# A change to a kernel

A Trainium2 kernel in Tile for eight cores. Each change is traced through the code before it is run; then its result is given, and at the end why.

## The inputs

From the reference program:

~~~python
kernel_name = 'mk_hybrid_d1_jaxref_r8_a8eea0'
~~~

The reference program's inputs, by name, type and shape, before any split over the cores:

~~~text
L0_attn_a_x: bfloat16 [1, 2048, 128]
L0_attn_a_Wq: bfloat16 [128, 128]
L0_attn_a_bq: bfloat16 [128]
L0_attn_a_Wk: bfloat16 [128, 8]
L0_attn_a_bk: bfloat16 [8]
L0_attn_a_Wv: bfloat16 [128, 8]
L0_attn_a_bv: bfloat16 [8]
L0_attn_a_Wo: bfloat16 [128, 128]
L0_attn_a_bo: bfloat16 [128]
L0_attn_b_W_toP: bfloat16 [128, 64]
L0_attn_b_W_U: bfloat16 [128, 64, 4]
L0_attn_b_W_F: bfloat16 [128, 64]
L0_attn_b_W_V: bfloat16 [64, 4]
L0_attn_b_W_lam: bfloat16 [64, 64]
L0_attn_b_B_mat: bfloat16 [64, 64]
L0_attn_b_C_mat: bfloat16 [64, 64]
L0_attn_b_W_fromP: bfloat16 [64, 128]
L0_ffn_sim_matrix: bfloat16 [128, 16]
L0_ffn_gates: bfloat16 [16]
L0_ffn_q_proj: bfloat16 [16, 128, 128]
L0_ffn_k_proj: bfloat16 [16, 128, 128]
L0_ffn_v_proj: bfloat16 [16, 128, 128]
L0_ffn_o_proj: bfloat16 [16, 128, 128]
~~~

## The kernel

This version passes the check below. Parts that the changes do not touch are left out, as marked.

~~~python
import numpy as np
import ml_dtypes
import concourse.bass as bass
import concourse.tile as tile
from concourse import mybir
from concourse.kernels.custom_comms.mesh import tile_mesh_allgather_device
F32 = mybir.dt.float32
F32R = mybir.dt.float32r
F16 = mybir.dt.float16
BF = mybir.dt.bfloat16
ALU = mybir.AluOpType
ACTF = mybir.ActivationFunctionType
AX = mybir.AxisListType
GROUPS = [list(range(8))]
T, D, NB = 2048, 128, 16
E = 16
def input_shard_spec():
    return {}
def _tables():
# ... lines 20 to 36 left out
    tri64 = (k % 64 <= q).astype(np.float32)
# ... lines 38 to 46 left out
    dims = [list(d) for d in ap.ap]
# ... lines 48 to 50 left out
def bc(ap, shape):
    return ap.to_broadcast(list(shape))
def exact(tc, I, out, tabs):
    nc = tc.nc
    V, S, PE, SP = nc.vector, nc.scalar, nc.tensor, nc.sync
    cf_d, csz_d, mk_d = tabs
    from contextlib import ExitStack
    with ExitStack() as es:
        cp = es.enter_context(tc.sbuf_pool(name="x_const", bufs=1))
        wk = es.enter_context(tc.sbuf_pool(name="x_work", bufs=1))
# ... lines 61 to 77 left out
        SP.dma_start(out=tri[:], in_=mk_d[:, 0, 7, :])
        V.tensor_copy(out=trf[:], in_=tri[:])
# ... lines 80 to 82 left out
        V.tensor_scalar(out=band[:, 15, :], in0=ops[:, 0:128], scalar1=0.5, scalar2=-3.0e38, op0=ALU.is_lt, op1=ALU.mult)
# ... lines 84 to 87 left out
        V.tensor_reduce(out=ind[:], in_=idf[:].rearrange("p (h d) -> p h d", d=8), axis=AX.X, op=ALU.add)
        def sqrt_inv(o, v, bias, scale=1.0):
# ... lines 90 to 108 left out
        def softmax_av(qT, KT, Vv, width, scale, b):
            for j in range(4):
                PE.matmul(ops[:, j * 512:(j + 1) * 512], lhsT=qT, rhs=KT[:, j * 512:(j + 1) * 512], start=True, stop=True)
            P = wk.tile([128, NB, 128], F32, name="x_P")
# ... lines 113 to 134 left out
        def mm(lhsT, rhs, n, rows=128):
# ... lines 136 to 138 left out
        with ExitStack() as st:
# ... lines 140 to 169 left out
            with tc.For_i(0, NB, 1) as b:
# ... lines 171 to 174 left out
                with tc.For_i(0, 16, 1) as h:
                    qh = wk.tile([128, 128], F32, name="x_qh")
                    V.tensor_scalar(out=qh[:], in0=qT[:], scalar1=ind[:, bass.ds(h, 1)], scalar2=None, op0=ALU.mult)
                    o = softmax_av(qh[:], KTa, Va, 8, float(1.0 / np.sqrt(8.0)), b)
                    V.tensor_copy(out=ob[:, bass.ds(h * 8, 8)], in_=o[:, 0:8])
                oT = tr(ob[:], "x_oT")
                y = wk.tile([128, 128], F32, name="x_y")
                V.tensor_tensor(out=y[:], in0=mm(oT[:], W[:, 144:272], 128), in1=bi[:, 144:272], op=ALU.add)
                V.tensor_tensor(out=X[:, bass.ds(b, 1), :], in0=X[:, bass.ds(b, 1), :], in1=y[:].unsqueeze(1), op=ALU.add)
        def ffn():
            with ExitStack() as st:
                fp = st.enter_context(tc.sbuf_pool(name="x_ffn", bufs=1))
                Wf = {}
                for nm in "qkvo":
                    Wf[nm] = fp.tile([128, E, 128], F32, name="x_W" + nm)
                    b_ = wk.tile([128, E, 128], BF, name="xb_p", tag="xb", bufs=2)
                    SP.dma_start(out=b_[:], in_=I["ffn_%s_proj" % nm][:, :, :].rearrange("e c h -> c e h"))
                    V.tensor_copy(out=Wf[nm][:], in_=b_[:])
                simb = fp.tile([128, E], BF, name="x_simb")
                gb = fp.tile([128, E], BF, name="x_gb")
                SP.dma_start(out=simb[:], in_=I["ffn_sim_matrix"][:, :])
                SP.dma_start(out=gb[:], in_=bc(I["ffn_gates"][:].unsqueeze(0), (128, E)))
                simf = fp.tile([128, E], F32, name="x_simf")
                sq = fp.tile([128, E], F32, name="x_sq")
                sg = fp.tile([128, E], F32, name="x_sg")
                ones = fp.tile([128, 128], F32, name="x_ones")
                V.memset(ones[:], 1.0)
                V.tensor_copy(out=simf[:], in_=simb[:])
                V.tensor_tensor(out=sq[:], in0=simf[:], in1=simf[:], op=ALU.mult)
                sqrt_inv(sq[:], mm(ones[:], sq[:], E), c[:, 1:2])
                V.tensor_tensor(out=simf[:], in0=simf[:], in1=sq[:], op=ALU.mult)
                S.activation(out=sg[:], in_=gb[:], func=ACTF.Exp, scale=-1.0)
                V.tensor_scalar(out=sg[:], in0=sg[:], scalar1=1.0, scalar2=None, op0=ALU.add)
# ... lines 208 to 211 left out
                RWf = fp.tile([128, NB, E], F32, name="x_RWf")
                with tc.For_i(0, NB, 1) as b:
# ... lines 214 to 217 left out
                    V.tensor_reduce(out=ri[:, 0:1], in_=xq[:], axis=AX.X, op=ALU.add)
                    sqrt_inv(ri[:, 0:1], ri[:, 0:1], c[:, 1:2])
                    lg = wk.tile([128, E], F32, name="x_lg")
                    V.scalar_tensor_tensor(out=lg[:], in0=mm(xnT[:], simf[:], E), scalar=ri[:, 0:1], in1=sg[:], op0=ALU.mult, op1=ALU.subtract)
# ... lines 222 to 226 left out
                    ex = wk.tile([128, E], F32, name="x_ex")
                    S.activation(out=ex[:], in_=lg[:], func=ACTF.Exp, bias=ri[:, 1:2])
                    tm = wk.tile([128, E], F32, name="x_tm")
# ... lines 230 to 232 left out
                    rw = wk.tile([128, E], F32, name="x_rw")
                    V.scalar_tensor_tensor(out=rw[:], in0=tm[:], scalar=ri[:, 2:3], in1=ex[:], op0=ALU.mult, op1=ALU.add, accum_out=ri[:, 3:4])
                    V.reciprocal(out=ri[:, 3:4], in_=ri[:, 3:4])
                    V.tensor_scalar(out=rw[:], in0=rw[:], scalar1=ri[:, 3:4], scalar2=None, op0=ALU.mult)
                    V.tensor_copy(out=RWf[:, bass.ds(b, 1), :], in_=rw[:].unsqueeze(1))
                    acc = wk.tile([128, 3, 128], F32, name="x_acc")
                    V.memset(acc[:], 0.0)
                    for e in range(E):
                        p = pp.tile([128, 512], F32, name="x_p3", tag="W")
                        for i, nm in enumerate("qkv"):
                            PE.matmul(p[:, i * 128:(i + 1) * 128], lhsT=xnT[:], rhs=Wf[nm][:, e, :], start=True, stop=True)
                        V.scalar_tensor_tensor(out=acc[:].rearrange("p a b -> p (a b)"), in0=p[:, 0:384], scalar=rw[:, e:e + 1],
                                               in1=acc[:].rearrange("p a b -> p (a b)"), op0=ALU.mult, op1=ALU.add)
                    for i, dst in ((0, QTf), (1, KTf)):
                        t = tr(acc[:, i, :], "x_tqk%d" % i)
                        V.tensor_copy(out=dst[:, bass.ds(b * 128, 128)], in_=t[:])
                    V.tensor_copy(out=Vf[:, bass.ds(b, 1), :], in_=acc[:, 2:3, :])
                with tc.For_i(0, NB, 1) as b:
                    qT = wk.tile([128, 128], F32, name="x_qT2")
                    V.tensor_copy(out=qT[:], in_=QTf[:, bass.ds(b * 128, 128)])
                    o = softmax_av(qT[:], KTf, Vf, 128, float(1.0 / np.sqrt(128.0)), b)
                    oT = tr(o[:], "x_oT2")
                    rw = wk.tile([128, 1, E], F32, name="x_rw2")
                    V.tensor_copy(out=rw[:], in_=RWf[:, bass.ds(b, 1), :])
                    y = wk.tile([128, 128], F32, name="x_y2")
                    V.tensor_copy(out=y[:].unsqueeze(1), in_=X[:, bass.ds(b, 1), :])
                    for e in range(E):
                        V.scalar_tensor_tensor(out=y[:], in0=mm(oT[:], Wf["o"][:, e, :], 128), scalar=rw[:, 0, e:e + 1], in1=y[:],
                                               op0=ALU.mult, op1=ALU.add)
                    V.tensor_copy(out=X[:, bass.ds(b, 1), :], in_=y[:].unsqueeze(1))
        ffn()
        with ExitStack() as st:
            sp_ = st.enter_context(tc.sbuf_pool(name="x_ssm", bufs=1))
            def ld(src, shape, name):
                t = sp_.tile(list(shape), F32, name="x_" + name)
                b_ = wk.tile(list(shape), BF, name="xb_" + name, tag="xb", bufs=2)
                SP.dma_start(out=b_[:], in_=src)
                V.tensor_copy(out=t[:], in_=b_[:])
                return t
            Wt = ld(I["attn_b_W_toP"][:, :], (128, 64), "toP")
            WF = ld(I["attn_b_W_F"][:, :], (128, 64), "WF")
            U = ld(I["attn_b_W_U"][:, :, :].rearrange("d p a -> d (p a)"), (128, 256), "U")
            Vv = ld(bc(I["attn_b_W_V"][:, :].flatten().unsqueeze(0), (128, 256)), (128, 256), "WV")
            lamW = ld(I["attn_b_W_lam"][:, :], (64, 64), "lamW")
            Bm = ld(I["attn_b_B_mat"][:, :], (64, 64), "Bm")
            Cm = ld(I["attn_b_C_mat"][:, :], (64, 64), "Cm")
            fP = ld(I["attn_b_W_fromP"][:, :], (64, 128), "fP")
            V.tensor_tensor(out=U[:], in0=U[:], in1=Vv[:], op=ALU.mult)
            us = sp_.tile([128, 64], F32, name="x_us")
            V.tensor_reduce(out=us[:], in_=U[:].rearrange("d (p a) -> d p a", a=4), axis=AX.X, op=ALU.add)
            V.tensor_tensor(out=Wt[:], in0=Wt[:], in1=us[:], op=ALU.add)
            car = sp_.tile([64, 1], F32, name="x_car")
            V.memset(car[:], 0.0)
            def sigm(src, name):
                g = wk.tile([64, 128], F32, name=name)
                V.tensor_scalar(out=g[:], in0=src, scalar1=-80.0, scalar2=None, op0=ALU.max)
                S.activation(out=g[:], in_=g[:], func=ACTF.Exp, scale=-1.0)
                V.tensor_scalar(out=g[:], in0=g[:], scalar1=1.0, scalar2=None, op0=ALU.add)
                V.reciprocal(out=g[:], in_=g[:])
                return g
            with tc.For_i(0, NB, 1) as b:
# ... lines 294 to 299 left out
                V.tensor_tensor_scan(out=s[:], data0=lam[:], data1=mm(Bm[:], t[:], 128, 64), initial=car[:], op0=ALU.mult, op1=ALU.add)
                V.tensor_copy(out=car[:], in_=s[:, 127:128])
                V.tensor_tensor(out=t[:], in0=mm(Cm[:], s[:], 128, 64), in1=t[:], op=ALU.add)
                y = wk.tile([128, 128], F32, name="x_y3")
                V.tensor_tensor(out=y[:], in0=mm(t[:], fP[:], 128), in1=xb[:], op=ALU.add)
                V.tensor_copy(out=X[:, bass.ds(b, 1), :], in_=y[:].unsqueeze(1))
        ffn()
        Xb = cp.tile([128, NB, 128], BF, name="x_Xb")
        V.tensor_copy(out=Xb[:], in_=X[:])
        SP.dma_start(out=out[0, :, :].rearrange("(b p) c -> p b c", p=128), in_=Xb[:])
def kernel(tc, ins, outs):
    nc = tc.nc
    V, S, G, PE, SP = nc.vector, nc.scalar, nc.gpsimd, nc.tensor, nc.sync
    out = outs[0]
    I = {k.replace("L0_", ""): v for k, v in ins.items()}
# ... lines 315 to 320 left out
    gp = tc.sbuf_pool(name="good", bufs=1)
# ... lines 322 to 324 left out
    with es:
        cp = es.enter_context(tc.sbuf_pool(name="const", bufs=1))
        wk = es.enter_context(tc.sbuf_pool(name="work", bufs=2))
        one = es.enter_context(tc.sbuf_pool(name="one", bufs=1))
        msA = es.enter_context(ExitStack())
        msA.enter_context(tc.manual_schedule(engines={mybir.EngineType.SP, mybir.EngineType.DVE, mybir.EngineType.PE, mybir.EngineType.Activation, mybir.EngineType.Pool}))
        xsrc = I["attn_a_x"][0, :, :].rearrange("(b p) c -> p b c", p=128)
# ... lines 332 to 335 left out
        bia = cp.tile([128, 356], BF, name="bia")
        csz = cp.tile([128, 24, 8], F32, name="csz")
        identf_t = cp.tile([128, 128], F32, name="identf")
        S.preload_act_table_set("natural_log_exp_and_others")
        S.dma_start(out=cb[:], in_=cb_d[:, :])
        S.dma_start(out=Wraw[:, 20:148], in_=I["attn_a_Wq"][:, :])
        S.dma_start(out=Wraw[:, 0:8], in_=I["attn_a_Wk"][:, :])
        for i in range(4):
            (SP if i < 3 else S).dma_start(out=x_sb[:, 4 * i:4 * i + 4, :], in_=xsrc[:, 4 * i:4 * i + 4, :])
        SP.dma_start(out=Wraw[:, 12:20], in_=I["attn_a_Wv"][:, :])
        for nm, a, b in (("attn_a_bk", 0, 8), ("attn_a_bv", 12, 20), ("attn_a_bq", 20, 148)):
# ... lines 347 to 352 stand in the diff
        for k in range(2):
            SP.dma_start(out=xo[:, k:k + 1, :], in_=xsrc[:, bass.ds(offs[k], 1), :])
        identf = identf_t[:]
        cenf = cp.tile([128, 128], F32, name="cenf")
        ident = cb[:, 0:128]
# ... lines 358 to 364 stand in the diff
        W64 = cp.tile([64, 64 + 64 + 64 + 128], BF, name="W64")
        hot = cp.tile([128, 16], F32, name="hot")
        lamB = cp.tile([128, 128], BF, name="lamB")
        G.memset(lamB[:], 0.0)
        mask = cp.tile([128, 2, 8, 128], BF, name="mask")
        Wp = {}
        for nm in ("q", "k", "v", "o"):
            Wp[nm] = cp.tile([128, E, 128], BF, name="Wp_" + nm)
        def warmer(pool, tag="warm"):
            w = pool.tile([128, 512], F32, name="warm", tag=tag)
            def run(n):
                for _ in range(n):
                    PE.matmul(w[:], lhsT=ident, rhs=x_sb[:, 0:4, :].rearrange("p a b -> p (a b)"), start=True, stop=True)
            return run
        eps = cp.tile([128, 4], F32, name="eps")
        ones_b = cp.tile([128, 128], BF, name="ones_b")
        ones_f = cp.tile([128, 128], F32, name="ones_f")
        QTOK = cp.tile([128, 16, 64], BF, name="QTOK")
        KZ = cp.tile([128, 25, 64], BF, name="KZ")
# ... lines 384 to 390 stand in the diff
        V.memset(eps[:, 3:4], 1.0)
        V.memset(ones_b[:], 1.0)
        V.memset(ones_f[:], 1.0)
        V.memset(KZ[:], 0.0)
        V.memset(QTOK[:, :, 48:64], 0.0)
# ... lines 396 to 409 stand in the diff
        for i in range(4):
            xT_ps = pO.tile([128, 1024], BF, name="xT_ps%d" % i, tag="o%d" % i)
            for j in range(4):
                PE.transpose(xT_ps[:, j * 128:(j + 1) * 128], x_sb[:, 4 * i + j, :], ident)
            if i == 2:
                S.copy(out=Wc[:], in_=Wc_ps[:, 0:212])
                S.copy(out=Wcf[:], in_=Wc_ps[:, 0:212])
                G.tensor_tensor(out=Wl[:], in0=Wcf[:], in1=Wc[:], op=ALU.subtract)
            S.copy(out=xT[:, 4 * i:4 * i + 4, :], in_=xT_ps[:, 0:512].rearrange("p (b c) -> p b c", c=128))
            if i == 1:
                pidP = nc.partition_id(engines=[ET.PE])
                wr3 = Wc_ps[:, 148:212].rearrange("p (h d) -> p h d", d=4)
                for dst, src in ((Wc_ps[:, 0:8], Wraw[:, 0:8]), (Wc_ps[:, 8:10], Wraw[:, 2:4]), (Wc_ps[:, 10:12], Wraw[:, 0:2]),
                                 (Wc_ps[:, 12:148], Wraw[:, 12:148]), (wr3[:, :, 0:2], wq3[:, :, 2:4]), (wr3[:, :, 2:4], wq3[:, :, 0:2])):
# ... lines 424 to 428 left out
        rz = cp.tile([128, 24], F32, name="rz")
        V.tensor_tensor(out=d1[:], in0=st[:, :, 1], in1=st[:, :, 4], op=ALU.subtract)
        V.tensor_tensor(out=d2[:], in0=st[:, :, 2], in1=st[:, :, 5], op=ALU.add)
        V.scalar_tensor_tensor(out=d1[:], in0=d1[:], scalar=32.0, in1=d1[:], op0=ALU.mult, op1=ALU.mult)
        V.tensor_tensor(out=d2[:], in0=d2[:], in1=d1[:], op=ALU.add)
# ... lines 434 to 440 stand in the diff
            for z in zs:
                b = 7 - z if z < 8 else z - 8
                PE.matmul(kv3[:, z, 0:20], lhsT=xT[:, b, :], rhs=W[:, 0:20], start=(z == 8 and W is Wc), stop=(W is Wl), skip_group_check=True)
        xTo = cp.tile([128, 2, 128], BF, name="xTo")
        for k in range(2):
            V.tensor_copy(out=xTo[:, k:k + 1, :], in_=xT[:, bass.ds(offs[k], 1), :])
        rso = cp.tile([128, 2], F32, name="rso")
        cso = cp.tile([128, 2, 8], F32, name="cso")
        bq3 = bia[:, 20:148].rearrange("p (h d) -> p h d", d=8)
        br3 = bia[:, 148:212].rearrange("p (h d) -> p h d", d=4)
        for dst, src in ((bia[:, 8:10], bia[:, 2:4]), (bia[:, 10:12], bia[:, 0:2]),
                         (br3[:, :, 0:2], bq3[:, :, 2:4]), (br3[:, :, 2:4], bq3[:, :, 0:2])):
            G.tensor_copy(out=dst, in_=src)
        q_ps = pO.tile([128, 512], F32, name="q_ps", tag="o1")
        for k in range(2):
            PE.matmul(q_ps[:, k * 192:(k + 1) * 192], lhsT=xTo[:, k, :], rhs=Wc[:, 20:212], start=True, stop=False)
# ... lines 457 to 466 stand in the diff
        qt = cp.tile([128, 2, 2, 16, 4], F32, name="qt")
        kr = cp.tile([128, 24, 2, 4], F32, name="kr")
        Vw = cp.tile([128, 17, 34], F32R, name="Vw")
        Vd = cp.tile([128, 2, 34], F32R, name="Vd")
        q0 = qn[:, :, 0:128].rearrange("p k (h d) -> p k h d", d=8)
        qr0 = qn[:, :, 128:192].rearrange("p k (h d) -> p k h d", d=4)
        def qsb(k):
# ... lines 474 to 486 stand in the diff
            V.tensor_copy(out=KZ[:, a:b, c:c + 16].rearrange("p s (r d) -> p s r d", d=8),
                          in_=bc(kv[:, a:b, 0:8].unsqueeze(2), (128, b - a, 2, 8)))
        for a, b, c in zr:
            V.tensor_tensor(out=KZ[:, a:b, c + 16:c + 24], in0=kv[:, a:b, 0:8], in1=KZ[:, a:b, c:c + 8], op=ALU.subtract)
        V.tensor_tensor(out=q0[:, :, :, 0:4], in0=qt[:, 0], in1=qt[:, 1], op=ALU.add)
        for k in range(2):
# ... lines 493 to 503 stand in the diff
        G.tensor_copy(out=Vw[:], in_=VZ[:, bass.ds(7 - pid, 17), :])
# ... lines 505 to 530 stand in the diff
        SP.dma_start(out=WtF[:, 64:128], in_=I["attn_b_W_F"][:, :])
        for k in range(2):
            SP.dma_start(out=lamB[64 * k:64 * k + 64, 64 * k:64 * k + 64], in_=I["attn_b_W_lam"][:, :])
        for k in range(2):
            SP.dma_start(out=hot[64 * k:64 * k + 64, :], in_=bc(cf_d[bass.ds(offs[k], 1), 0:16], (64, 16)))
        SP.dma_start(out=W64[:, 64:128], in_=I["attn_b_B_mat"][:, :])
        SP.dma_start(out=W64[:, 128:192], in_=I["attn_b_C_mat"][:, :])
        SP.dma_start(out=W64[:, 192:320], in_=I["attn_b_W_fromP"][:, :])
        SP.dma_start(out=Wo[:], in_=I["attn_a_Wo"][:, :])
# ... lines 540 to 573 stand in the diff
        WuF = cp.tile([128, 128], F32, name="WuF")
        Wtf = cp.tile([128, 128], F32, name="Wtf")
        WCF = cp.tile([128, 128], F32, name="WCF")
        lamF = cp.tile([128, 128], F32, name="lamF")
        sel = cp.tile([128, 2, 64], F32, name="sel")
        WT = cp.tile([64, 192], F32, name="WT")
        Wof = cp.tile([128, 128], F32, name="Wof")
        xob = cp.tile([128, 2, 128], F32, name="xob")
        identh_t = cp.tile([128, 128], F16, name="identh")
        identh = identh_t[:]
        big = cp.tile([128, 2, 8], F32, name="big")
        G.memset(big[:], 3.0e38)
        rwT = cp.tile([128, 256], BF, name="rwT")
        G.memset(rwT[:], 0.0)
# ... lines 588 to 616 stand in the diff
                V.tensor_copy(out=W64f[:, 64:320], in_=W64[:, 64:320])
                V.tensor_copy(out=lamF[:], in_=lamB[:])
                V.tensor_copy(out=WuF[:, 64:128], in_=WtF[:, 64:128])
# ... lines 620 to 634 stand in the diff
            (S.copy if c % 2 else V.tensor_copy)(out=oS[:, c * 512:(c + 1) * 512], in_=O_t[c][0:34, :])
        LA = cp.tile([128, 34], F32, name="LA")
        lA = LA[:, 0:32].rearrange("p (h k) -> p h k", k=2)
        rl = cp.tile([128, 16, 2], F32, name="rl")
        oM = cp.tile([128, 16, 2, 8], F32, name="oM")
        oN = cp.tile([128, 2, 16, 8], F32, name="oN")
# ... lines 641 to 648 stand in the diff
            hs = slice(8 * i, 8 * i + 8)
            V.reciprocal(out=rl[:, hs], in_=ot4[:, :, :, 16])
# ... lines 651 to 657 stand in the diff
            PE.transpose(oT_ps[:, 0:128], oN[:, k].rearrange("p a b -> p (a b)"), identf)
            S.copy(out=oT[:, k * 128:(k + 1) * 128], in_=oT_ps[:, 0:128])
# ... lines 660 to 666 stand in the diff
        msA.close()
        psA.close()
        ENG = {mybir.EngineType.DVE, mybir.EngineType.PE, mybir.EngineType.Activation}
        def stats(xin, l2):
            s6 = wk.tile([128, 2, 6], F32, name="s6")
            mv = wk.tile([128, 2, 2], F32, name="mv")
# ... lines 673 to 679 left out
            if l2:
                lnw = wk.tile([128, 2], F32, name="lnw")
                riv = wk.tile([128, 2], F32, name="riv")
                S.activation(out=lnw[:], in_=mv[:, :, 1], func=ACTF.Ln, scale=128.0, bias=eps[:, 2:3])
            S.activation(out=lnv[:], in_=mv[:, :, 1], func=ACTF.Ln, bias=eps[:, 0:1])
            if l2:
                S.activation(out=riv[:], in_=lnw[:], func=ACTF.Exp, scale=-0.5)
            S.activation(out=rs[:], in_=lnv[:], func=ACTF.Exp, scale=-0.5)
            return rs, riv, mv
        def ffn(xin, xout, L, M, li, after=None):
            st_ = ExitStack()
            with st_:
                st_.enter_context(tc.manual_schedule(engines=ENG))
                pp = st_.enter_context(tc.psum_pool(name="ffn_ps%d" % li, bufs=1, reuse_waits="tile"))
                warm_up = warmer(pp)
                xrT = wk.tile([128, 256], F32, name="xrT")
                for k in range(2):
                    sl = slice(k * 128, (k + 1) * 128)
                    xr_ps = pp.tile([128, 512], F32, name="xr_ps%d" % k, tag="b%d" % k)
                    PE.transpose(xr_ps[:, 0:128], xin[:, k, :], identf)
                    S.copy(out=xrT[:, sl], in_=xr_ps[:, 0:128])
                warm_up(1)
                lg_ps = pp.tile([128, 512], F32, name="lg_ps", tag="b2")
                for k in range(2):
                    PE.matmul(lg_ps[:, k * 16:(k + 1) * 16], lhsT=xrT[:, k * 128:(k + 1) * 128], rhs=simc[:], start=True, stop=True)
                if li == 1:
                    wt_ps = pp.tile([128, 512], F32, name="wt_ps", tag="rb", bufs=4)
                    PE.transpose(wt_ps[0:64, 0:128], Weff[:], identf)
                    PE.transpose(wt_ps[0:64, 128:192], W64f[:, 128:192], identf[0:64, 0:64])
                warm_up(2 if li == 1 else 6)
                rs, riv, mv = stats(xin, True)
                if li == 1:
                    S.copy(out=WT[:], in_=wt_ps[0:64, 0:192])
                    wf_ps = pp.tile([128, 512], F32, name="wf_ps", tag="rb", bufs=4)
# ... lines 714 to 717 left out
                    warm_up(3)
# ... lines 719 to 729 left out
                for k in range(2):
                    S.activation(out=ex[:, k, :], in_=lg[:, k, :], func=ACTF.Exp, bias=npm[:, k:k + 1])
                if li == 1:
                    S.copy(out=WuF[:, 0:64], in_=wf_ps[:, 0:64])
                    S.copy(out=Wtf[:], in_=wf_ps[:, 64:192])
                    S.copy(out=WCF[:], in_=wf_ps[:, 192:320])
# ... lines 736 to 746 left out
                for k in range(2):
                    V.scalar_tensor_tensor(out=val[:, k, :], in0=tm[:, k, :], scalar=ia[:, k:k + 1], in1=pe_[:, k, :],
                                           op0=ALU.mult, op1=ALU.add, accum_out=sm[:, k:k + 1])
                V.reciprocal(out=sm[:], in_=sm[:])
                rw = wk.tile([128, 2, 16], BF, name="rw")
                V.tensor_tensor(out=rw[:], in0=val[:], in1=bc(sm[:].unsqueeze(2), (128, 2, 16)), op=ALU.mult)
                rt_ps = pp.tile([128, 1024], BF, name="rt_ps", tag="b0")
                for k in range(2):
                    PE.transpose(rt_ps[0:16, k * 128:(k + 1) * 128], rw[:, k, :], ident)
# ... lines 756 to 759 left out
                for k in range(2):
                    G.tensor_scalar(out=xn[:, k, :], in0=xin[:, k, :], scalar1=mv[:, k, 0:1], scalar2=rs[:, k:k + 1], op0=ALU.subtract, op1=ALU.mult)
                for k in range(2):
                    PE.transpose(xt_ps[:, k * 128:(k + 1) * 128], xn[:, k, :], identh)
                S.copy(out=xtb[:], in_=xt_ps[:, 0:256])
                RW = wk.tile([128, E, 256], F16, name="RW", bufs=1)
                xs = wk.tile([128, E, 256], F16, name="xs", bufs=1)
# ... lines 767 to 772 left out
                Kall = wk.tile([128, 8, 256], F16, name="Kall", bufs=1)
                Vall = wk.tile([128, 8, 2, 128], F16, name="Vall", bufs=1)
                rbs = {}
                def spread(g):
                    rb = pp.tile([128, 512], F32, name="rb", tag="rb", bufs=4)
                    for j in range(2):
                        PE.matmul(rb[:, j * 256:(j + 1) * 256], lhsT=bc(ident[:, 2 * g + j:2 * g + j + 1], (128, 128)), rhs=rwT[:],
                                  start=True, stop=True)
                    rbs[g] = rb[:].rearrange("p (a b) -> p a b", b=256)
                def keep(g):
                    S.copy(out=RW[:, 2 * g:2 * g + 2, :], in_=rbs[g])
                def scale(g, direct=False, eng=V):
                    gs = slice(2 * g, 2 * g + 2)
                    eng.tensor_tensor(out=xs[:, gs, :], in0=rbs[g] if direct else RW[:, gs, :],
                                      in1=bc(xtb[:].unsqueeze(1), (128, 2, 256)), op=ALU.mult)
                done = []
                def kproj(g):
                    for e in (2 * g, 2 * g + 1):
                        PE.matmul(k_ps[:, 0:256], lhsT=Wp["k"][:, e, :], rhs=xs[:, e, :], start=not done, stop=len(done) == 15)
                        done.append(e)
# ... lines 793 to 796 left out
                scale(0)
                scale(1, eng=G)
                scale(3, True)
                scale(2)
# ... lines 801 to 807 left out
                scale(6, True)
                scale(7, True)
                scale(4)
                scale(5)
                for g in (3, 2, 1, 6, 7, 4, 5):
                    kproj(g)
                S.copy(out=kst[:], in_=k_ps[:, 0:256])
                tile_mesh_allgather_device(tc, Kall[:], kst[:], "R p f -> S p R f", replica_groups=GROUPS, stream="k")
                for e in range(E):
                    for k in range(2):
                        PE.matmul(v_ps[:, k * 128:(k + 1) * 128], lhsT=xs[:, e, k * 128:(k + 1) * 128], rhs=Wp["v"][:, e, :],
                                  start=(e == 0 and k == 0), stop=(e == E - 1), skip_group_check=True)
                V.tensor_copy(out=vst[:], in_=v_ps[:, 0:256].rearrange("p (a b) -> p a b", b=128))
                for g in (6, 7):
                    S.copy(out=RW[:, 2 * g:2 * g + 2, :], in_=rbs[g])
                tile_mesh_allgather_device(tc, Vall[:], vst[:], "R p b f -> S p R b f", replica_groups=GROUPS, stream="v")
                for e in range(E):
                    PE.matmul(q_ps[:, 0:256], lhsT=Wp["q"][:, e, :], rhs=xs[:, e, :], start=(e == 0), stop=(e == E - 1))
                S.copy(out=qst[:], in_=q_ps[:, 0:256])
            st_ = ExitStack()
            with st_:
                st_.enter_context(tc.manual_schedule(engines=ENG))
                pp = st_.enter_context(tc.psum_pool(name="ffa_ps%d" % li, bufs=1, reuse_waits="tile"))
                PA = wk.tile([128, 8, 256], BF, name="PA", bufs=1)
                PB = wk.tile([128, 8, 128], BF, name="PB", bufs=1)
# ... lines 833 to 897 left out
        with st_:
            st_.enter_context(tc.manual_schedule(engines=ENG))
            pp = st_.enter_context(tc.psum_pool(name="ssm_ps", bufs=1, reuse_waits="tile"))
            rs, _, mv = stats(x2, False)
            xn = wk.tile([128, 2, 128], F32, name="xnb")
            warm_up = warmer(pp)
# ... lines 904 to 981 left out
        SP.dma_start(out=ov[:, 0:8, :], in_=fin[:, :, 0, :])
        S.dma_start(out=ov[:, 8:16, :], in_=hi)
        with tc.psum_pool(name="cnt_ps", bufs=1) as pp:
# ... lines 985 to 993 left out
~~~

## The check

Each version is built for the chip and then run in the instruction-level simulator with its race detector on. The run must end, and the outputs must be finite and agree with the reference within bounds. A version can fail by a data race, a semaphore race, a deadlock, NaN or inf, wrong values, a read of memory that it has not written, or a refusal by the build. The simulator fills memory that was never written with NaN and refuses most reads of bytes that still belong to an earlier tile. Tile gives a tile its slot at its first write; tiles of one tag take their slots in the order in which the code first writes them, while other ready work may be reordered; a deadlock over slots is found when the kernel is built.

## Change 1, to the kernel above

~~~diff
--- before.py
+++ after.py
@@ -347,6 +347,8 @@
             SP.dma_start(out=bia[:, a:b], in_=bc(I[nm][:].unsqueeze(0), (128, b - a)))
         SP.dma_start(out=csz[:], in_=csz_d[:, :, :])
         SP.dma_start(out=identf_t[:], in_=cf_d[:, :])
+        sim = cp.tile([128, E], BF, name="sim")
+        SP.dma_start(out=sim[:], in_=I["ffn_sim_matrix"][:, :])
         ET = mybir.EngineType
         pid = nc.partition_id(engines=[ET.SP, ET.DVE, ET.Pool])
         offs = (pid, 15 - pid)
@@ -358,7 +360,6 @@
         cen = cb[:, 128:256]
         tri64 = cb[:, 256:384]
         Wo = cp.tile([128, 128], BF, name="Wo")
-        sim = cp.tile([128, E], BF, name="sim")
         WU = cp.tile([128, 64, 4], BF, name="WU")
         WV = cp.tile([128, 256], BF, name="WV")
         WtF = cp.tile([128, 128], BF, name="WtF")
@@ -384,7 +385,6 @@
         VZ = cp.tile([128, 24, 34], F32R, name="VZ")
         KT = cp.tile([128, 9, 128], BF, name="KT")
         QT = cp.tile([128, 2048], BF, name="QT")
-        QT2 = cp.tile([128, 2048], BF, name="QT2")
         V.memset(eps[:, 0:1], 1e-5)
         V.memset(eps[:, 1:2], 1e-12)
         V.memset(eps[:, 2:3], 1e-17)
@@ -396,14 +396,13 @@
         G.memset(VZ[:].bitcast(F32), 0.0)
         G.tensor_copy(out=VZ[:, 0:8, 16:17], in_=bc(ones_f[:, 0:1].unsqueeze(1), (128, 8, 1)))
         G.tensor_copy(out=VZ[:, 8:24, 33:34], in_=bc(ones_f[:, 0:1].unsqueeze(1), (128, 16, 1)))
-        G.memset(QT[64:128], 0.0)
         wq3 = Wraw[:, 20:148].rearrange("p (h d) -> p h d", d=8)
         psA = es.enter_context(ExitStack())
-        pS = psA.enter_context(tc.psum_pool(name="pS", bufs=3))
+        pS = psA.enter_context(tc.psum_pool(name="pS", bufs=2))
         pO = psA.enter_context(tc.psum_pool(name="pO", bufs=1))
         xT = cp.tile([128, NB, 128], BF, name="xT")
         st = cp.tile([128, NB, 6], F32, name="st")
-        Wc_ps = pS.tile([128, 512], F32, name="Wc_ps", tag="S")
+        Wc_ps = pS.tile([128, 1024], F32, name="Wc_ps", tag="S")
         Wc = cp.tile([128, 212], BF, name="Wc")
         Wl = cp.tile([128, 212], BF, name="Wl")
         Wcf = cp.tile([128, 212], F32, name="Wcf")
@@ -434,7 +433,7 @@
         S.activation(out=d1[:], in_=d2[:], func=ACTF.Ln, scale=1.0 / 128.0, bias=eps[:, 0:1])
         S.activation(out=rz[:, 8:24], in_=d1[:], func=ACTF.Exp, scale=-0.5)
         S.activation(out=rz[:, 0:8], in_=rev(d1[:, 0:8]), func=ACTF.Exp, scale=-0.5)
-        kv_ps = pS.tile([128, 512], F32, name="kv_ps", tag="S")
+        kv_ps = pS.tile([128, 1024], F32, name="kv_ps", tag="S")
         kv3 = kv_ps[:, 0:480].rearrange("p (b c) -> p b c", c=20)
         first = list(range(8, 20)) + list(range(8))
         for zs, W in ((first, Wc), (first, Wl), (range(20, 24), Wc), (range(20, 24), Wl)):
@@ -457,10 +456,18 @@
             PE.matmul(q_ps[:, k * 192:(k + 1) * 192], lhsT=xTo[:, k, :], rhs=Wl[:, 20:212], start=False, stop=True)
         for k in range(2):
             G.tensor_copy(out=cso[:, k:k + 1, :], in_=csz[:, bass.ds(offs[k] + 8, 1), :])
+        simf = cp.tile([128, E], F32, name="simf")
+        sim2 = cp.tile([128, E], F32, name="sim2")
+        simn = cp.tile([128, E], F32, name="simn")
+        simc = cp.tile([128, E], F32, name="simc")
+        G.tensor_copy(out=simf[:], in_=sim[:])
+        G.tensor_tensor(out=sim2[:], in0=simf[:], in1=simf[:], op=ALU.mult)
         for k in range(2):
             G.tensor_copy(out=rso[:, k:k + 1], in_=rz[:, bass.ds(offs[k] + 8, 1)])
         warm_up = warmer(pO, "o2")
-        warm_up(6)
+        ss_ps = pO.tile([128, 512], F32, name="ss_ps", tag="o3")
+        PE.matmul(ss_ps[:, 0:E], lhsT=ones_f[:], rhs=sim2[:], start=True, stop=True)
+        warm_up(7)
         kv = cp.tile([128, 24, 12], F32, name="kv")
         vz = cp.tile([128, 24, 8], F32, name="vz")
         qn = cp.tile([128, 2, 192], F32, name="qn")
@@ -474,13 +481,15 @@
             V.scalar_tensor_tensor(out=qn[:, k, :], in0=q_ps[:, k * 192:(k + 1) * 192], scalar=rso[:, k:k + 1], in1=bia[:, 20:212], op0=ALU.mult, op1=ALU.add)
         V.tensor_tensor(out=kv[:], in0=kv3[:, :, 0:12], in1=bc(rz[:].unsqueeze(2), (128, 24, 12)), op=ALU.mult)
         S.copy(out=vz[:], in_=kv3[:, :, 12:20])
+        S.activation(out=sim2[:], in_=ss_ps[:, 0:E], func=ACTF.Ln, bias=eps[:, 1:2])
+        S.activation(out=sim2[:], in_=sim2[:], func=ACTF.Exp, scale=-0.5)
+        V.tensor_tensor(out=kv[:], in0=kv[:], in1=bc(bia[:, 0:12].unsqueeze(1), (128, 24, 12)), op=ALU.add)
         qsb(0)
-        V.tensor_tensor(out=kv[:], in0=kv[:], in1=bc(bia[:, 0:12].unsqueeze(1), (128, 24, 12)), op=ALU.add)
-        qsb(1)
         V.tensor_tensor(out=kr[:, :, 0, :], in0=kv[:, :, 0:4], in1=csz[:, :, 0:4], op=ALU.mult)
         V.tensor_tensor(out=kr[:, :, 1, :], in0=kv[:, :, 8:12], in1=csz[:, :, 4:8], op=ALU.mult)
+        qsb(1)
+        V.tensor_tensor(out=kv[:, :, 0:4], in0=kr[:, :, 0, :], in1=kr[:, :, 1, :], op=ALU.add)
         V.tensor_tensor(out=qt[:, 0], in0=q0[:, :, :, 0:4], in1=bc(cso[:, :, 0:4].unsqueeze(2), (128, 2, 16, 4)), op=ALU.mult)
-        V.tensor_tensor(out=kv[:, :, 0:4], in0=kr[:, :, 0, :], in1=kr[:, :, 1, :], op=ALU.add)
         V.tensor_tensor(out=qt[:, 1], in0=qr0, in1=bc(cso[:, :, 4:8].unsqueeze(2), (128, 2, 16, 4)), op=ALU.mult)
         zr = ((0, 8, 0), (8, 24, 24))
         for a, b, c in zr:
@@ -493,11 +502,16 @@
             c = 24 * k
             V.tensor_copy(out=QTOK[:, :, c:c + 8], in_=q0[:, k])
             S.copy(out=QTOK[:, :, c + 16:c + 24], in_=q0[:, k])
+        PE.matmul(ss_ps[:, 64:64 + E], lhsT=cenf[:], rhs=simn[:], start=True, stop=True)
+        V.tensor_copy(out=simc[:], in_=ss_ps[:, 64:64 + E])
+        kx = cp.tile([64, 64], BF, name="kx")
         for k in range(2):
             c = 24 * k
             V.tensor_tensor(out=QTOK[:, :, c + 8:c + 16], in0=q0[:, k], in1=QTOK[:, :, c:c + 8], op=ALU.subtract)
         G.tensor_tensor(out=vz[:], in0=vz[:], in1=bc(rz[:].unsqueeze(2), (128, 24, 8)), op=ALU.mult)
         G.tensor_tensor(out=vz[:], in0=vz[:], in1=bc(bia[:, 12:20].unsqueeze(1), (128, 24, 8)), op=ALU.add)
+        G.tensor_tensor(out=simn[:], in0=simf[:], in1=sim2[:], op=ALU.mult)
+        G.tensor_scalar(out=cenf[:], in0=identf, scalar1=-1.0 / 128.0, scalar2=None, op0=ALU.add)
         for a, b, c in ((0, 8, 0), (8, 24, 17)):
             G.tensor_copy(out=VZ[:, a:b, c:c + 8], in_=vz[:, a:b, :])
             G.tensor_tensor(out=VZ[:, a:b, c + 8:c + 16], in0=vz[:, a:b, :], in1=VZ[:, a:b, c:c + 8].bitcast(F32), op=ALU.subtract)
@@ -505,26 +519,27 @@
         for h in range(2):
             G.tensor_copy(out=Vd[0:64, h, :], in_=Vw[64 * h:64 * h + 64, 0, :])
             G.tensor_copy(out=Vd[64:128, h, :], in_=Vw[64 * h:64 * h + 64, 16, :])
-        kt_ps = [pS.tile([128, 1024], BF, name="kt_ps%d" % i, tag="S") for i in range(2)]
-        kt9_ps = pO.tile([128, 1024], BF, name="kt9_ps", tag="m")
-        kt3 = [t[:, 0:512].rearrange("p (g c) -> p g c", c=128) for t in kt_ps]
+        kt_ps = [pS.tile([128, 1024], F32, name="kt_ps%d" % i, tag="S") for i in range(2)]
+        kt3 = [t[:].bitcast(BF)[:, 0:640].rearrange("p (g c) -> p g c", c=128) for t in kt_ps]
         npid = pidP * (-1)
         for g in range(9):
-            PE.transpose(kt3[g // 4][:, g % 4, :] if g < 8 else kt9_ps[:, 0:128], KZ[:, bass.ds(npid + (7 + 2 * g), 2), :].rearrange("p a b -> p (a b)"), ident)
+            PE.transpose(kt3[0][:, g, :] if g < 4 else kt3[1][:, g - 4, :], KZ[:, bass.ds(npid + (7 + 2 * g), 2), :].rearrange("p a b -> p (a b)"), ident)
         S.copy(out=KT[:, 0:4, :], in_=kt3[0][:, 0:4, :])
-        S.copy(out=KT[:, 4:8, :], in_=kt3[1][:, 0:4, :])
-        warm_up(1)
+        S.copy(out=KT[:, 4:9, :], in_=kt3[1][:, 0:5, :])
         QT3 = QT[:].rearrange("p (n c) -> p n c", c=128)
-        for hf in range(2):
-            qt_ps = pO.tile([128, 1024], BF, name="qt_ps%d" % hf, tag="o%d" % (3 * hf))
-            qt3 = qt_ps[:].rearrange("p (g c) -> p g c", c=128)
-            for g in range(4):
-                PE.transpose(qt3[:, g, :], QTOK[:, 2 * (4 * hf + g):2 * (4 * hf + g) + 2, :].rearrange("p a b -> p (a b)"), ident)
-            for i in range(2):
-                (S.copy if (hf, i) == (1, 0) else V.tensor_copy)(out=QT3[0:64, 8 * i + 4 * hf:8 * i + 4 * hf + 4, :], in_=qt3[64 * i:64 * i + 64, 0:4, :])
+        for c in (0, 2, 1, 3):
+            qt_ps = pO.tile([128, 1024], BF, name="qt_ps%d" % c, tag="o%d" % c)
+            qt3 = qt_ps[:, 0:512].rearrange("p (g c) -> p g c", c=128)
+            for j in range(4):
+                h = 2 * (4 * (c % 2) + j) + c // 2
+                PE.transpose(qt3[:, j, :], bc(QTOK[:, h:h + 1, :], (128, 2, 64)), ident)
+            (S.copy if c == 2 else V.tensor_copy)(out=QT3[:, 4 * c:4 * c + 4, :], in_=qt3[:, 0:4, :])
+        V.tensor_copy(out=kx[:], in_=KT[0:64, 0, 64:128])
+        V.tensor_copy(out=KT[0:64, 0, 64:128], in_=KT[0:64, 8, 0:64])
+        V.tensor_copy(out=KT[0:64, 8, 0:64], in_=kx[:])
+        V.tensor_copy(out=KT[64:128, 8, :], in_=KT[0:64, 8, :])
         for nm, a, b in (("attn_a_bo", 212, 340), ("ffn_gates", 340, 356)):
             SP.dma_start(out=bia[:, a:b], in_=bc(I[nm][:].unsqueeze(0), (128, b - a)))
-        SP.dma_start(out=sim[:], in_=I["ffn_sim_matrix"][:, :])
         SP.dma_start(out=WU[:], in_=I["attn_b_W_U"][:, :, :])
         SP.dma_start(out=WV[:], in_=bc(I["attn_b_W_V"][:, :].flatten().unsqueeze(0), (128, 256)))
         SP.dma_start(out=WtF[:, 0:64], in_=I["attn_b_W_toP"][:, :])
@@ -540,34 +555,26 @@
         for nm in ("k", "v", "q", "o"):
             SP.dma_start(out=Wp[nm][:], in_=I["ffn_%s_proj" % nm][:, :, :].rearrange("e c h -> c e h"))
         SP.dma_start(out=mask[:], in_=mk_d[:, :, bass.ds(7 - pid, 8), :])
-        V.tensor_copy(out=KT[0:64, 0, 64:128], in_=kt9_ps[0:64, 0:64])
-        V.tensor_copy(out=KT[0:64, 8, 0:64], in_=kt3[0][0:64, 0, 64:128])
-        V.tensor_copy(out=KT[0:64, 8, 64:128], in_=kt9_ps[0:64, 64:128])
-        V.tensor_copy(out=KT[64:128, 8, :], in_=kt9_ps[64:128, 0:128])
         scA = float(1.0 / np.sqrt(np.float32(8.0)))
         O_t = [pO.tile([128, 512], F32, name="O%d" % c, tag="o%d" % c) for c in range(4)]
-        order = [2, 4, 0, 6, 8, 10, 16, 12, 14] + list(range(1, 16, 2))
+        units = [(g, c) for g in (1, 2, 0, 3) for c in (0, 2, 1, 3)] + [(8, 0)] + [(g, c) for g in (4, 5, 6) for c in (0, 2, 1, 3)] + [(7, c) for c in range(4)]
         pend = []
         navs = [0] * 4
         def flush(n):
             while len(pend) > n:
-                P, sl_, c = pend.pop(0)
-                if sl_ == 16:
-                    P3 = P[:].rearrange("p (a b) -> p a b", b=64)
-                    for d in range(2):
-                        cc = 2 * c + d
+                P, g, c = pend.pop(0)
+                if g == 8:
+                    for cc in range(4):
                         navs[cc] += 1
-                        PE.matmul(O_t[cc][0:34, :].rearrange("p (a b) -> p a b", b=128)[:, :, 64:128], lhsT=Vd[:, 1, :], rhs=P3[:, 4 * d:4 * d + 4, :],
+                        PE.matmul(O_t[cc][0:34, :].rearrange("p (a b) -> p a b", b=128)[:, :, 64:128], lhsT=Vd[:, 1, :],
+                                  rhs=P[:, cc // 2, :].rearrange("p (a b) -> p a b", b=64)[:, 4 * (cc % 2):4 * (cc % 2) + 4, :],
                                   start=False, stop=navs[cc] == 17, skip_group_check=True)
                     continue
-                navs[c] += 1
-                PE.matmul(O_t[c][0:34, :], lhsT=Vw[:, sl_, :] if sl_ else Vd[:, 0, :], rhs=P[:], start=navs[c] == 1, stop=navs[c] == 17,
-                          skip_group_check=True)
+                for i in range(2):
+                    navs[c] += 1
+                    PE.matmul(O_t[c][0:34, :], lhsT=Vw[:, 2 * g + i, :] if g + i else Vd[:, 0, :], rhs=P[:, i, :],
+                              start=navs[c] == 1, stop=navs[c] == 17, skip_group_check=True)
         sg = cp.tile([128, E], F32, name="sg")
-        simf = cp.tile([128, E], F32, name="simf")
-        sim2 = cp.tile([128, E], F32, name="sim2")
-        simn = cp.tile([128, E], F32, name="simn")
-        simc = cp.tile([128, E], F32, name="simc")
         Y = cp.tile([128, 64, 4], F32, name="Y")
         Weff = cp.tile([128, 64], F32, name="Weff")
         W64f = cp.tile([64, 320], F32, name="W64f")
@@ -588,29 +595,25 @@
         zz = cp.tile([128, 128], F32, name="zz")
         G.memset(zz[:], 0.0)
         G.tensor_copy(out=sel[:], in_=bc(identf[:, 0:64].unsqueeze(1), (128, 2, 64)))
-        G.tensor_scalar(out=cenf[:], in0=identf, scalar1=-1.0 / 128.0, scalar2=None, op0=ALU.add)
-        for idx, s in enumerate(order):
-            for c in (0, 1) if s == 16 else (0, 1, 2, 3) if s == 15 else (0, 2, 1, 3):
-                s_ps = pS.tile([128, 512], F32, name="s_ps", tag="S")
-                PE.matmul(s_ps[:], lhsT=KT[:, s // 2, :],
-                          rhs=(QT2 if s % 2 else QT)[:, c * 512:(c + 1) * 512] if s != 16 else QT3[:, 8 * c:8 * c + 8, 64:128], start=True, stop=True)
-                P = wk.tile([128, 512], F32R, name="P", bufs=10)
-                S.activation(out=P[:], in_=s_ps[:], func=ACTF.Exp, scale=scA)
-                if s in (0, 16):
-                    w = 64 if s else 128
-                    V.tensor_tensor(out=P[:].rearrange("p (a b) -> p a b", b=w), in0=P[:].bitcast(F32).rearrange("p (a b) -> p a b", b=w),
-                                    in1=bc(tri64[:, 0:w].unsqueeze(1), (128, 512 // w, w)), op=ALU.mult)
-                pend.append((P, s, c))
-                flush(4 if idx in (0, 1, 2, 3, 6) else 3)
-            if idx == 3:
-                V.memset(QT2[0:64, :], 0.0)
-                V.tensor_copy(out=QT2[64:128, :], in_=QT[0:64, :])
-            if idx == 4:
+        for idx, (g, c) in enumerate(units):
+            s_ps = pS.tile([128, 1024], F32, name="s_ps", tag="S")
+            for i in range(2):
+                rows = slice(64 * i, 64 * i + 64)
+                PE.matmul(s_ps[:, 512 * i:512 * i + 512], lhsT=KT[rows, g, :],
+                          rhs=QT3[rows, 8 * i:8 * i + 8, 64:128] if g == 8 else QT[rows, c * 512:(c + 1) * 512], start=True, stop=True)
+            P = wk.tile([128, 2, 512], F32R, name="P", bufs=6)
+            S.activation(out=P[:].rearrange("p a b -> p (a b)"), in_=s_ps[:], func=ACTF.Exp, scale=scA)
+            if g in (0, 8):
+                w, Pm = (128, P[:, 0:1, :]) if g == 0 else (64, P[:])
+                Pm = Pm.rearrange("p i (a b) -> p (i a) b", b=w)
+                n = 4 if g == 0 else 16
+                V.tensor_tensor(out=Pm, in0=Pm.bitcast(F32), in1=bc(tri64[:, 0:w].unsqueeze(1), (128, n, w)), op=ALU.mult)
+            pend.append((P, g, c))
+            flush(2)
+            if idx == 12:
                 S.activation(out=sg[:], in_=bia[:, 340:356], func=ACTF.Exp, scale=-1.0)
                 V.tensor_scalar(out=sg[:], in0=sg[:], scalar1=1.0, scalar2=None, op0=ALU.add)
                 V.reciprocal(out=sg[:], in_=sg[:])
-                V.tensor_copy(out=simf[:], in_=sim[:])
-                V.tensor_tensor(out=sim2[:], in0=simf[:], in1=simf[:], op=ALU.mult)
                 V.tensor_tensor(out=Y[:], in0=WU[:], in1=WV[:].rearrange("p (a b) -> p a b", b=4), op=ALU.mult)
                 V.tensor_reduce(out=Weff[:], in_=Y[:], axis=AX.X, op=ALU.add)
                 V.tensor_tensor(out=Weff[:], in0=Weff[:], in1=WtF[:, 0:64], op=ALU.add)
@@ -620,15 +623,6 @@
                 V.tensor_copy(out=Wof[:], in_=Wo[:])
                 V.tensor_tensor(out=xob[:], in0=xo[:], in1=bc(bia[:, 212:340].unsqueeze(1), (128, 2, 128)), op=ALU.add)
                 V.tensor_copy(out=identh, in_=ident)
-            if idx == 8:
-                ss_ps = pO.tile([128, 512], F32, name="ss_ps", tag="m")
-                PE.matmul(ss_ps[:, 0:E], lhsT=ones_f[:], rhs=sim2[:], start=True, stop=True)
-                S.activation(out=sim2[:], in_=ss_ps[:, 0:E], func=ACTF.Ln, bias=eps[:, 1:2])
-                S.activation(out=sim2[:], in_=sim2[:], func=ACTF.Exp, scale=-0.5)
-                G.tensor_tensor(out=simn[:], in0=simf[:], in1=sim2[:], op=ALU.mult)
-            if idx == 10:
-                PE.matmul(ss_ps[:, 64:64 + E], lhsT=cenf[:], rhs=simn[:], start=True, stop=True)
-                V.tensor_copy(out=simc[:], in_=ss_ps[:, 64:64 + E])
         flush(0)
         oS = cp.tile([34, 2048], F32, name="oS")
         for c in range(4):
@@ -641,8 +635,8 @@
         oT = cp.tile([128, 256], F32, name="oT")
         oN5 = oN[:].rearrange("p k (g i) d -> p i g k d", i=2)
         for i in range(2):
-            ot_ps = pS.tile([128, 512], F32, name="ot_ps", tag="S")
-            ot3 = ot_ps[:].rearrange("p (h c) -> p h c", c=64)
+            ot_ps = pS.tile([128, 1024], F32, name="ot_ps", tag="S")
+            ot3 = ot_ps[:, 0:512].rearrange("p (h c) -> p h c", c=64)
             for g in range(8):
                 PE.transpose(ot3[:, g, 0:34], oS[:, (8 * i + g) * 128:(8 * i + g + 1) * 128], identf[0:34, 0:34])
             ot4 = ot3[:, :, 0:34].rearrange("p h (k c) -> p h k c", k=2)
@@ -651,7 +645,7 @@
             V.tensor_reduce(out=oM[:, hs], in_=ot4[:, :, :, 0:16].rearrange("p h k (c d) -> p h k d c", c=2), axis=AX.X, op=ALU.add)
             V.tensor_tensor(out=oN5[:, i], in0=oM[:, hs], in1=bc(rl[:, hs].unsqueeze(3), (128, 8, 2, 8)), op=ALU.mult)
             S.copy(out=lA[:, hs], in_=ot4[:, :, :, 16])
-        warm_up = warmer(pO, "m")
+        warm_up = warmer(pO, "o2")
         warm_up(4)
         for k in range(2):
             oT_ps = pO.tile([128, 512], F32, name="oT_ps%d" % k, tag="o%d" % k)
@@ -660,7 +654,7 @@
         warm_up(1)
         x1 = cp.tile([128, 2, 128], F32, name="x1")
         for k in range(2):
-            pr_ps = pO.tile([128, 512], F32, name="pr_ps%d" % k, tag="o%d" % (2 + k))
+            pr_ps = pO.tile([128, 512], F32, name="pr_ps%d" % k, tag="o%d" % k)
             PE.matmul(pr_ps[:, 0:128], lhsT=oT[:, k * 128:(k + 1) * 128], rhs=Wof[:], start=True, stop=True)
             V.tensor_tensor(out=x1[:, k, :], in0=pr_ps[:, 0:128], in1=xob[:, k, :], op=ALU.add)
         warm_up(2)
~~~

### Trace

1. The diff, hunk by hunk.
- 347/358: the `sim` tile and its load move up to the first loads.
- 384/396: `QT2` and `G.memset(QT[64:128], 0.0)` go. `pS` has `bufs=2`, and `Wc_ps` becomes [128, 1024] F32.
- 434: `kv_ps` becomes [128, 1024].
- 457: `simf`, `sim2`, `simn`, `simc` are made here. Pool writes `simf` and `sim2`. `ss_ps` takes tag "o3" and one matmul; `warm_up(7)`.
- 474: Ln and Exp on `sim2`; q and k vector lines are reordered.
- 493: a second `ss_ps` matmul from `cenf` and `simn`, a copy into `simc`, tile `kx`, then Pool writes of `simn` and `cenf`.
- 505: two `kt_ps` tiles hold nine transposes; QT comes from doubled QTOK blocks; swap through `kx`.
- 540: `units` replaces `order`; `flush` works on pairs.
- 588/620: the score loop is over pairs with `P` [128, 2, 512]; the old `sim` blocks are removed.
- 641 to 660: `ot_ps` [128, 1024], warmer on "o2", `pr_ps` on "o0"/"o1".

2. PSUM space. Does it fit? `pS`: 2 slots of 1024 × 4 = 4096 bytes, two banks each, 4 banks. `pO`: tags o0 to o3, `bufs=1`, one bank each, 4 banks. The sum is 8, the size the Trainium skill's PSUM page gives. The printed uses of tag "m" (`kt9_ps`, `ss_ps`, the late warmer) are all changed away. Fits as far as the printed lines show.

3. SBUF. `P` goes from 10 × 2048 = 20480 to 6 × 4096 = 24576 bytes; `QT2` gives back 4096. `kx` adds 128 bytes. The growth is small, and no total can be formed.

4. `sim` early. Its load precedes `G.tensor_copy(out=simf[:], in_=sim[:])`, which precedes the `sim2` product and `PE.matmul(ss_ps[:, 0:E], lhsT=ones_f[:], rhs=sim2[:], ...)`. `ones_f` is set by `V.memset(ones_f[:], 1.0)`. Tag o3 held `xT_ps3`, whose only printed reader is the S.copy in its loop. The Ln reads `ss_ps[:, 0:E]` and `eps[:, 1:2]`, both written; Exp then rewrites `sim2`. Each producer precedes its reader here.

5. The second half of that chain, in code order:
- `PE.matmul(ss_ps[:, 64:64 + E], lhsT=cenf[:], rhs=simn[:], start=True, stop=True)`
- `V.tensor_copy(out=simc[:], in_=ss_ps[:, 64:64 + E])`
- then the QTOK subtracts, two `vz` operations on G,
- then `G.tensor_tensor(out=simn[:], in0=simf[:], in1=sim2[:], op=ALU.mult)`
- and `G.tensor_scalar(out=cenf[:], in0=identf, ...)`.

Who writes `simn` before the matmul? The tile is created in hunk 457. From there to the matmul every line is either in a hunk or printed (467 to 473, 487 to 492), and none names `simn` as an output. The only write comes after the matmul. `cenf` has the same order: its former write before the score loop is deleted, and the new one stands below the matmul.

6. Could the dependency tracking turn this round, since Pool runs beside PE? Dependencies are taken from the access history as instructions are traced. When the matmul is traced, `simn` has no earlier writer, so there is no read-after-write edge. The later Pool write gets at most a write-after-read edge behind the matmul. That fixes the wrong order instead of curing it. Different engines being free to run in parallel does not help: nothing makes PE wait for Pool. A tile also gets its slot at its first write, and here the first access is a read.

7. Does the old code show an order that worked? There, `cenf` was written before the loop, `simn` at `idx == 8` and the matmul came at `idx == 10`. The producer preceded the consumer; the change inverts this.

8. Score pairs. For i = 0, 1 the matmuls use rows 0:64 and 64:128, different row groups, and write columns 0:512 and 512:1024: 2048 bytes each, hence different banks. The skill's PSUM page forbids different row tiles in one bank; this does not happen.

9. QT. `bc(QTOK[:, h:h + 1, :], (128, 2, 64))` doubles a 64-wide head block, so the transpose fills all 128 rows; the removed zeroing is no longer needed because each score matmul now takes only 64 rows of KT and QT. For c=0: h = 0, 2, 4, 6; c=1: 8, 10, 12, 14; c=2: 1, 3, 5, 7; c=3: 9 to 15 odd. In the old code chunk 8i+4hf+g held head 2(4hf+g)+i: c=1 means hf=1, i=0. It agrees.

10. KT. Nine groups: four in `kt3[0]`, five in `kt3[1]`, 5 × 128 × 2 = 1280 bytes, inside one bank. The swap through `kx` saves block 0's columns 64:128 before overwriting them, puts group 8's low columns there, then writes the saved ones to group 8. The last copy mirrors rows 0:64 to 64:128 for the i=1 matmul of g == 8. It closes.

11. Accumulation counts. Each c gets two matmuls for each g in 0 to 7, 16 in all, and one from g == 8: 17. The first unit is g=1, so `navs[c] == 1` starts on a full-width matmul; the last is g=7, reaching 17. Masks: g=0 covers 4 × 128 of half 0; g=8 covers 16 × 64 = 1024. Both agree with P.

12. Late tags. `pr_ps` on o0/o1 follows `oT_ps` on the same tags, whose S.copy readers are earlier in the code. The warmer on o2 follows O2, read into `oS` above. No cycle appears.

13. Weighing. The attention regrouping closes. The matmul in step 5 reads `simn`, a tile nobody has written, on every schedule, and `cenf` has no printed earlier write either. A NaN in `simc` would follow only after that read, so the read itself is met first. The forecast is a failure by a read of unwritten memory, with the refusal possibly already raised when the kernel is built.

Verdict before the run: it reads memory that it has not written, or goes out of bounds (chance of passing: 3 in 100).

### Result

The version was refused by the build.

~~~text
AssertionError: matmul: the stationary operand (lhsT) lowers to [[1024, 128], [0, 2], [1, 64]], which must be a [K, M] pattern with exactly one free dimension (got 3 dims including the partition dim); slice or rearrange lhsT so its free dims merge (the compiler back end: "RHS AP can only have one free dimension")
~~~

## Trying a fix

The message refuses a stationary operand `[[1024, 128], [0, 2], [1, 64]]`. The 1024 is QTOK's row, 16 × 64 elements; 0, 2 is the broadcast of `bc(QTOK[:, h:h + 1, :], (128, 2, 64))`, and 1, 64 the head. The transpose takes its data as `lhsT`, and steps 0 and 1 cannot merge into one free dimension. The new QT loop sets this off. With the score matmuls left as they are, a repair needs a contiguous operand and Q on both row halves. Transposing head pairs again and copying each half twice costs no SBUF, unlike a doubled tile. No other printed stationary operand has this form. Independently, step 5's reversed order stays: the `ss_ps` matmul reads `simn` and `cenf` before Pool writes them, so the matmul and its copy must move below those writes.

~~~diff
--- before.py
+++ after.py
@@ -503,6 +503,4 @@
             V.tensor_copy(out=QTOK[:, :, c:c + 8], in_=q0[:, k])
             S.copy(out=QTOK[:, :, c + 16:c + 24], in_=q0[:, k])
-        PE.matmul(ss_ps[:, 64:64 + E], lhsT=cenf[:], rhs=simn[:], start=True, stop=True)
-        V.tensor_copy(out=simc[:], in_=ss_ps[:, 64:64 + E])
         kx = cp.tile([64, 64], BF, name="kx")
         for k in range(2):
@@ -513,4 +511,6 @@
         G.tensor_tensor(out=simn[:], in0=simf[:], in1=sim2[:], op=ALU.mult)
         G.tensor_scalar(out=cenf[:], in0=identf, scalar1=-1.0 / 128.0, scalar2=None, op0=ALU.add)
+        PE.matmul(ss_ps[:, 64:64 + E], lhsT=cenf[:], rhs=simn[:], start=True, stop=True)
+        V.tensor_copy(out=simc[:], in_=ss_ps[:, 64:64 + E])
         for a, b, c in ((0, 8, 0), (8, 24, 17)):
             G.tensor_copy(out=VZ[:, a:b, c:c + 8], in_=vz[:, a:b, :])
@@ -528,11 +528,14 @@
         S.copy(out=KT[:, 4:9, :], in_=kt3[1][:, 0:5, :])
         QT3 = QT[:].rearrange("p (n c) -> p n c", c=128)
-        for c in (0, 2, 1, 3):
-            qt_ps = pO.tile([128, 1024], BF, name="qt_ps%d" % c, tag="o%d" % c)
+        for hf in range(2):
+            qt_ps = pO.tile([128, 1024], BF, name="qt_ps%d" % hf, tag="o%d" % hf)
             qt3 = qt_ps[:, 0:512].rearrange("p (g c) -> p g c", c=128)
             for j in range(4):
-                h = 2 * (4 * (c % 2) + j) + c // 2
-                PE.transpose(qt3[:, j, :], bc(QTOK[:, h:h + 1, :], (128, 2, 64)), ident)
-            (S.copy if c == 2 else V.tensor_copy)(out=QT3[:, 4 * c:4 * c + 4, :], in_=qt3[:, 0:4, :])
+                h = 2 * (4 * hf + j)
+                PE.transpose(qt3[:, j, :], QTOK[:, h:h + 2, :].rearrange("p a b -> p (a b)"), ident)
+            for i in range(2):
+                c = 2 * i + hf
+                for d in range(2):
+                    (S.copy if d == i else V.tensor_copy)(out=QT3[64 * d:64 * d + 64, 4 * c:4 * c + 4, :], in_=qt3[64 * i:64 * i + 64, 0:4, :])
         V.tensor_copy(out=kx[:], in_=KT[0:64, 0, 64:128])
         V.tensor_copy(out=KT[0:64, 0, 64:128], in_=KT[0:64, 8, 0:64])
~~~

The pair transpose is the form that the passing kernel used, and the eight copies fill all sixteen blocks of QT in both row halves. The moved matmul now follows its Pool producers in the trace. No SBUF or PSUM is added, and tags o0 and o1 have no later reader of their earlier tiles. Left are risks that the refusal hid: two-bank `s_ps` reads, 64-row score matmuls, the bitcast `kt_ps` view and an SBUF total that cannot be formed. A pass is more likely than not. Chance of passing: 77 in 100.

The patched version passed the check.

The run confirms that the version with both repairs builds and passes; it was not run on a chip. The patch cures the refusal. It gives up the doubled transposes: four full-height copies become eight 64-row copies.

No run tested the moved `simn` matmul alone, so that hunk is not proven. "must move below" is too strong: raising the Pool writes above the matmul would also do. So is "needs a contiguous operand": one free dimension is enough.

## Why change 1 failed

The data of a transpose is its stationary operand: the Trainium skill's TensorE page gives `out = in.T @ identity`. That such an operand has exactly one free dimension is the build's rule, taken from the message.

Before the change, two real heads flattened with `.rearrange("p a b -> p (a b)")` kept it. A zero step alone is not the trouble: `bc(ident[:, ...], (128, 128))` is an `lhsT` in the passing code.

On a chip. The build refuses this version, so no program exists and nothing reaches a chip.

The trace in hindsight. Step 9 went wrong. It checked which heads land where and that 128 rows are filled, and assumed the doubled operand itself legal. The neighbouring `KZ[...]` transpose flattens a real pair, which a zero-step pair cannot match as a plain view.

Steps 5 and 7 describe an order that the printed lines do show: the matmul on `cenf` and `simn` stands above the only printed writes that could feed it. The patched version has the producers first. What the check would have reported for the old order was not run.

Step 13 went wrong as well. Its "The attention regrouping closes" rests on step 9 and is false, and its forecast rests on the read alone, though a refusal by the build comes before any simulated read. Its aside that the build might already refuse the read is not shown by this run: the matmul stands earlier in the code, yet the message is about another operand.

To carry over. When a change gives a transpose or matmul a new view as stationary operand, broadcast or not, write out its [step, count] pairs and check that the free dimensions merge into one. Weigh such a build rule ahead of any fault that only the simulator can meet.
